# A change to a kernel

A Trainium2 kernel in raw Bass. Each change is traced through the code before it is run; then its result is given, and at the end why.

## The inputs

From the reference program:

~~~python
kernel_name = 'mk_adaln_ffn_d1_seqx_r4_50c2d7'
_drawn_inputs = setup_inputs
def setup_inputs(seed: int=0):
    np.random.seed(seed)
    _w = jnp.asarray
    def _rec_inputs():
        import jax
        import jax.numpy as jnp
        _rk = jax.random.key(seed)
        x = -1.394e-06 + 0.9999 * jax.random.normal(jax.random.fold_in(_rk, 1), (16, 256, 512), jnp.float32)
        _lenS = 256 - jax.random.randint(jax.random.fold_in(_rk, 7), (16,), 0, max(1, 256 // 4) + 1, jnp.int32)
        _lenS2 = 256 - jax.random.randint(jax.random.fold_in(_rk, 8), (16,), 0, max(1, 256 // 4) + 1, jnp.int32)
        cond_2048 = -0.00499425 + 1.0058 * jax.random.normal(jax.random.fold_in(_rk, 11), (16, 512), jnp.float32)
        return (x, cond_2048)
    x, cond_2048 = _rec_inputs()
    def _L0_cond_setup():
        import jax, jax.numpy as jnp
        import numpy as np
        B, T, D = (16, 128, 512)
        key = jax.random.key(seed)
        k0, k1, k2, k3 = jax.random.split(key, 4)
        scale = 1.0 / np.sqrt(D)
        return {'initial_state': jax.random.normal(k0, (B, D), jnp.float32), 'inputs': jax.random.normal(k1, (B, T, D), jnp.float32), 'W_ih': jax.random.normal(k2, (D, 3 * D), jnp.float32) * scale, 'W_hh': jax.random.normal(k3, (D, 3 * D), jnp.float32) * scale, 'b_ih': jnp.zeros((3 * D,), jnp.float32), 'b_hh': jnp.zeros((3 * D,), jnp.float32)}
    _L0_cond_all = _L0_cond_setup()
    _L0_cond_in = {k: v for k, v in _L0_cond_all.items() if k in ('W_ih', 'W_hh', 'b_ih', 'b_hh')}
    del _L0_cond_all
    def _L0_ffn_setup():
        import jax, jax.numpy as jnp
        import numpy as np
        NUM_EXPERTS = 16
        C = 1.0
        key = jax.random.key(seed)
        k1, k2, k3 = jax.random.split(key, 3)
        b, s, h = (4, 512, 512)
        return {'x': jax.random.normal(k1, (b, s, h), dtype=jnp.float32), 'router_w': jax.random.normal(k2, (h, NUM_EXPERTS), dtype=jnp.float32) * 0.02, 'router_b': jnp.zeros((NUM_EXPERTS,), dtype=jnp.float32), 'expert_w': jax.random.normal(k3, (h, h), dtype=jnp.float32) * 0.02, 'expert_b': jnp.zeros((h,), dtype=jnp.float32)}
    _L0_ffn_all = _L0_ffn_setup()
    _L0_ffn_in = {k: v for k, v in _L0_ffn_all.items() if k in ('router_w', 'router_b', 'expert_w', 'expert_b')}
    del _L0_ffn_all
    return {'x': x, 'cond_2048': cond_2048, 'L0_cond_W_ih': _L0_cond_in['W_ih'], 'L0_cond_W_hh': _L0_cond_in['W_hh'], 'L0_cond_b_ih': _L0_cond_in['b_ih'], 'L0_cond_b_hh': _L0_cond_in['b_hh'], 'L0_ffn_router_w': _L0_ffn_in['router_w'], 'L0_ffn_router_b': _L0_ffn_in['router_b'], 'L0_ffn_expert_w': _L0_ffn_in['expert_w'], 'L0_ffn_expert_b': _L0_ffn_in['expert_b']}
def setup_inputs(seed=0):
    import zlib
    import numpy as np
    out = dict(_drawn_inputs(seed))
    spreads = {'L0_cond_b_ih': (0.0, 0.8),
     'L0_cond_b_hh': (0.0, 0.8),
     'L0_ffn_router_b': (0.0, 0.8),
     'L0_ffn_expert_b': (0.0, 0.718)}
    factors = {'cond_2048': 8.0, 'L0_cond_W_hh': 4.561, 'L0_ffn_router_w': 3.627}
    for name, (base, spread) in spreads.items():
        noise = np.random.default_rng([zlib.crc32(name.encode()), seed]).standard_normal(out[name].shape)
        drawn = base * np.exp(spread * noise) if base else spread * noise
        out[name] = jnp.asarray(drawn.astype(out[name].dtype))
    for name, factor in factors.items():
        out[name] = (out[name] * factor).astype(out[name].dtype)
    return out
~~~

## The kernel

This version passes the check below. Parts that the changes do not touch are left out, as marked.

~~~python
import concourse.bass as bass
from concourse import mybir
from contextlib import ExitStack
def gru_expert_choice_kernel(nc, x, cond, w_ih, w_hh, b_ih, b_hh, router_w, router_b, expert_w, expert_b, out):
    F32, F16, BF16, U16 = mybir.dt.float32, mybir.dt.float16, mybir.dt.bfloat16, mybir.dt.uint16
    ALU = mybir.AluOpType
    ACT = mybir.ActivationFunctionType
    AX = mybir.AxisListType
    B, T, D = x.shape
    NE = router_w.shape[1]
    P = 128
    Q = 32
    J = P // Q
    K = D // P
    KH = K // 2
    G = 3
    S = Q // B
    TT = P // B
    NT = T // TT
    NB = T // S
    CAP = (B * T) // NE
    NG = 4
    NI = P // NE
    QUAD = 4
    SEG = B * NG
    HC = KH * Q
    IN, R_, Z_, HN = 0, HC, 2 * HC, 3 * HC
    GC = 4 * HC
    PAIRS = 3
    GROUP = 2 * S
    GROUPS = T // GROUP
    UPPER_ROUNDS, LOWER_ROUNDS = 14 // 2, 16 // 2
    XS = 16
    SOFT_AT, EXP_AT = [4, 5, 6, 12, 13, 14, 15], 7
    PAD = P
    IN_LOOP = 12
    UNITS = K * 4
    FIRST = 18
# ... lines 39 to 50 stand in the diff
    x_rows = x.rearrange("b (n t) d -> n b t d", t=TT)
    out_rows = out.rearrange("b (n t) d -> n b t d", t=TT)
    ctx = ExitStack()
    with ctx:
        def sb(name, shape, dt=F32):
            return ctx.enter_context(nc.sbuf_tensor(name, shape, dt))
        def pb(name, shape):
            return ctx.enter_context(nc.psum_tensor(name, shape, F32))
        def sem(name):
            return ctx.enter_context(nc.semaphore(name))
        whh = sb("whh", [P, K, G, D])
        wih = sb("wih", [P, K, 1 + G, D])
        we = sb("we", [P, K, D])
        wr = sb("wr", [P, 2, K, Q])
        be = sb("be", [P, D])
        br = sb("br", [P, 1])
        bias = sb("bias", [P, 2, GC])
        zeros = sb("zeros", [P, SEG])
        zeros16 = sb("zeros16", [P, D], BF16)
        warm = sb("warm", [P, 2])
        x_in = sb("x_in", [P, 2, D])
        xT = sb("xT", [P, 2, K, P])
        xS = sb("xS", [P, 2, 4, KH, 2, Q])
        w_sums = sb("w_sums", [P, 2, KH, G, D // 2])
        p5 = sb("p5", [P, HN])
        p7 = sb("p7", [P, HN])
        tok = sb("tok", [P, PAD + NT * D])
        half_h = sb("half_h", [P, K, B])
# ... lines 79 to 82 left out
        zT = [sb(f"zT{a}", [P, KH, Q]) for a in range(2)]
        nT = [sb(f"nT{a}", [P, KH, Q]) for a in range(2)]
        z_h = [sb(f"z_h{a}", [P, KH, B]) for a in range(2)]
        new_n = [sb(f"new_n{a}", [P, KH, B]) for a in range(2)]
        def tile(n):
            return tok[:, PAD + n * D:PAD + (n + 1) * D]
        x_first = tile(NT - 2)
        h0 = tile(NT - 3)[0:B, :]
        h0_t = tile(NT - 1)[:, 0:K * B]
        ident = tile(NT - 4)[:, 0:P]
        ones = tile(NT - 4)[0:1, P:P + Q]
        bih, bhh = (tok[0:1, PAD + n * D:PAD + (n + G) * D].rearrange("p (g c) -> p g c", g=G) for n in (NT - 8, NT - 12))
        xs = sb("xs", [P, XS, D])
        def xs_tile(n):
            late = n - XS
            if late < 0:
                return xs[:, n, :]
            if late < K * G:
                return whh[:, late // G, late % G, :]
# ... lines 102 to 109 stand in the diff
        upper = upper_bits[:, :]
        by_token_scores = sb("by_token_scores", [P, P])
        scores = by_token_scores[:, :].rearrange("p (n e) -> p n e", e=NE)
        same_expert = sb("same_expert", [P, P], F16)
        before = sb("before", [P, P], F16)
        group_of = sb("group_of", [P, NI])
        row = sb("row", [P, P // NE])
        row_inv = sb("row_inv", [P, P // NE])
        thr_upper = sb("thr_upper", [P, 1])
        thr_lower = sb("thr_lower", [P, 1])
        thr = sb("thr", [P, 1])
        target = sb("target", [P, 3])
        cand = sb("cand", [P, 3])
# ... lines 123 to 146 stand in the diff
        whh_loaded = [sem(f"whh_loaded{kc}") for kc in range(K)]
        b_loaded = sem("b_loaded")
        ffn_w_loaded = sem("ffn_w_loaded")
        start_zeroed = sem("start_zeroed")
        ones_ready = sem("ones_ready")
        ident_ready = sem("ident_ready")
        zeros16_ready = sem("zeros16_ready")
        pad_cleared = sem("pad_cleared")
        wih_turned = sem("wih_turned")
# ... lines 156 to 197 left out
        ffn_stored = sem("ffn_stored")
        log_done = sem("log_done")
        soft = sem("soft")
        log_taken = sem("log_taken")
        soft_exp = sem("soft_exp")
        shifted = sem("shifted")
        cand_ready = sem("cand_ready")
        cnt_own = sem("cnt_own")
        cnt_all = sem("cnt_all")
# ... lines 207 to 212 stand in the diff
        R_summed = sem("R_summed")
        chosen_ready = sem("chosen_ready")
        weight_done = sem("weight_done")
        xs_loaded = [sem(f"xs_loaded{p}") for p in range(4)]
        out_ready = sem("out_ready")
        stored = sem("stored")
        ctx.enter_context(nc.allow_low_precision(reason="whole numbers of at most D, exact in float16"))
        block = ctx.enter_context(nc.Block())
        @block.sync
        def _(sp):
            def load_x(n):
                for i in range(J):
                    for r in range(S):
                        rows = slice(Q * i + B * r, Q * i + B * (r + 1))
                        sp.dma_start(x_in[rows, n % 2, :].rearrange("p (jk c) -> p jk c", c=Q),
                                     x_blocks[n, i, r]).then_inc(x_loaded[n % 2], 16)
            sp.dma_start(x_first, x_rows[0]).then_inc(first_loaded, 16)
            for kc in range(K):
                sp.dma_start(wih[:, kc, 1:, :].rearrange("p g d -> p (g d)"),
# ... lines 232 to 241 left out
            for i in range(NI):
# ... lines 243 to 245 left out
            def load_xs(n):
                sp.dma_start(xs_tile(n), x_rows[n]).then_inc(xs_loaded[n // 8], 16)
            for n in range(2, NT):
# ... lines 249 to 257 left out
            sp.wait_ge(gh_done[1], T)
            for n in range(XS, NT):
                if n > XS:
                    sp.wait_ge(cnt_all, n - XS)
                load_xs(n)
            for i in range(0, NT, 2):
                sp.wait_ge(out_ready, i + 1)
                sp.dma_start(out_rows[OUT_ORDER[i]], tile(OUT_ORDER[i])).then_inc(stored, 16)
            sp.wait_ge(stored, NT * 16)
# ... lines 267 to 300 left out
        def _(act):
            act.dma_start(bih[:, 0, :], b_ih.rearrange("(o g c) -> o g c", o=1, g=G)[:, 2]).then_inc(b_loaded, 16)
            act.dma_start(bih[:, 1:, :], b_ih.rearrange("(o g c) -> o g c", o=1, g=G)[:, 0:2]).then_inc(b_loaded, 16)
            act.dma_start(bhh, b_hh.rearrange("(o g c) -> o g c", o=1, g=G)).then_inc(b_loaded, 16)
# ... lines 305 to 311 left out
            def begin_group(g):
                preset_hn(gates[2 * g % PAIRS][1], 1)
                preset_bank(gates[2 * g % PAIRS][0], 0).then_inc(first_preset, 1)
# ... lines 315 to 318 left out
            def copy_p6(g):
                third, fourth = gates[(2 * g + 1) % PAIRS]
# ... lines 321 to 325 left out
                nc.scalar.activation(third[:, IN:HN], gates[2 * g % PAIRS][1][:, IN:HN], ACT.Copy).then_inc(p6_copied, 1)
            def take_p5(g):
                act.wait_ge(p5_done, g)
                nc.scalar.activation(p5[:, :], gates[(2 * g + 1) % PAIRS][1][:, IN:HN], ACT.Copy).then_inc(p5_taken, 1)
            def take_p7(g):
                act.wait_ge(p7_done, g)
                nc.scalar.activation(p7[:, :], gates[(2 * g + 1) % PAIRS][0][:, IN:HN], ACT.Copy).then_inc(p7_taken, 1)
            def tanh_rz(t, a):
                act.wait_ge(gh_done[a], t + 1)
                nc.scalar.activation(th[a][:, :, :].rearrange("p g c -> p (g c)"), gates[t // S % PAIRS][a][:, R_:HN], ACT.Tanh,
# ... lines 336 to 339 left out
            def preset_ffn(n):
                earlier = [m for m in range(min(n, IN_PSUM)) if bank(m) is bank(n)]
                if earlier:
                    act.wait_ge(ffn_stored, earlier[-1] + 1)
                nc.scalar.activation(bank(n)[:, :], be[:, :], ACT.Copy).then_inc(ffn_preset, 1)
            def store_ffn(n):
                act.wait_ge(ffn_done, n + 1)
                act.wait_ge(log_done, n // QUAD + 1)
                nc.scalar.activation(tile(n), bank(n)[:, :], ACT.Copy).then_inc(ffn_stored, 1)
# ... lines 349 to 352 left out
            for a in range(2):
                nc.scalar.activation(bias[:, a, :], gates[0][a][:, 0:GC], ACT.Copy).then_inc(bias_ready, 1)
            act.wait_ge(bias_ready, 2)
            for a in range(2):
                preset_bank(gates[1][a], a).then_inc(preset[a], 1)
            act.wait_ge(h0_ready, 1)
            begin_group(1)
            for t in range(T):
# ... lines 361 to 375 left out
                if t % (2 * QUAD * TT) == EXP_AT and t >= 2 * QUAD * TT:
                    exp_scores(t // (2 * QUAD * TT) - 1)
# ... lines 378 to 384 left out
                if t == T - GROUP - 1:
                    preset_ffn(IN_LOOP)
                    preset_ffn(IN_LOOP + 1)
                if t == T - GROUP + 1:
                    preset_ffn(IN_LOOP + 2)
                    preset_ffn(IN_LOOP + 3)
                    store_ffn(IN_LOOP - 1)
                    preset_ffn(IN_LOOP + 4)
            preset_ffn(IN_LOOP + 5)
            exp_scores(NG - 1)
            def count_third(r, key):
# ... lines 396 to 409 stand in the diff
            for i in range(NT):
                if OUT_ORDER[i] >= IN_PSUM and OUT_ORDER[i] + BANKS < NT:
                    act.wait_ge(out_ready, i + 1)
                    preset_ffn(OUT_ORDER[i] + BANKS)
                if i % 2:
                    act.wait_ge(out_ready, i + 1)
                    act.dma_start(out_rows[OUT_ORDER[i]], tile(OUT_ORDER[i])).then_inc(stored, 16)
        @block.tensor
        def _(pe):
            def by_tile(w, kc, a):
                return w[:, kc, 0:G, a * HC * J:(a + 1) * HC * J].rearrange("p g (k j c) -> p j g k c", j=J, c=Q)
            def project(q, a, kc):
                for j in range(J):
                    mm = nc.tensor.matmul(gates[q][a][Q * j:Q * (j + 1), IN:HN].rearrange("b (g k c) -> b g k c", g=G, k=KH),
                                          xT[:, 0, kc, Q * q:Q * (q + 1)], by_tile(wih, kc, a)[:, j],
                                          start=False, stop=(kc == K - 1), skip_group_check=True)
                return mm
            def product(ps, rows, columns):
                for k in range(KH):
                    for j in range(J):
                        mm = nc.tensor.matmul(ps[Q * j:Q * (j + 1), IN:HN].rearrange("b (g k c) -> b g k c", g=G, k=KH),
                                              rows(k), columns(k, j), start=False, stop=(k == KH - 1), skip_group_check=True)
                return mm
            def part(half, a):
                return lambda k, j: by_tile(wih, half * KH + k, a)[:, j]
            def t3(k, j):
                return wih[:, 0:G, G, k * HC * J:(k + 1) * HC * J].rearrange("p g (k j c) -> p j g k c", j=J, c=Q)[:, j]
            def w_sum(i):
                return lambda k, j: w_sums[:, i, k, :, :].rearrange("p g (k j c) -> p j g k c", j=J, c=Q)[:, j]
            def x_part(g, block, half):
                n, first = g // 2, (g % 2 * 2 + block) * Q
                return lambda k: xT[:, n % 2, half * KH + k, first:first + Q]
            def x_sum(g, i):
                return lambda k: xS[:, g // 2 % 2, i - 1, k, g % 2, :]
            def products(t):
                g, s = t // GROUP + 1, t % GROUP
                if s == 0 and g > 1:
                    pe.wait_ge(p7_added, g - 1)
                    product(gates[(2 * g - 1) % PAIRS][0], x_part(g - 1, 1, 1), w_sum(1))
                if g == GROUPS:
                    return
                first, second = gates[2 * g % PAIRS]
                third, fourth = gates[(2 * g + 1) % PAIRS]
# ... lines 453 to 466 left out
                if s == 3:
                    pe.wait_ge(p6_copied, g)
                    pe.wait_ge(xS_ready, g // 2 * 4 + 4)
                    product(third, x_sum(g, 3), t3).then_inc(p7_done, 1)
                    pe.wait_ge(p5_added, g)
                    product(second, x_sum(g, 4), part(1, 1))
            def recurrent(t, a, kc):
                s = t % S
                rows = B if s == 0 else Q
                if t == 0:
                    columns = h0_t[:, kc * B:(kc + 1) * B]
# ... lines 478 to 480 left out
                for j in range(J):
                    mm = nc.tensor.matmul(gates[t // S % PAIRS][a][Q * j:Q * j + rows, R_:GC].rearrange("b (g k c) -> b g k c", g=G, k=KH),
                                          columns, by_tile(whh, kc, a)[:, j],
                                          start=False, stop=(kc == K - 1), skip_group_check=True)
                if kc == K - 1:
                    mm.then_inc(gh_done[a], 1)
# ... lines 487 to 508 left out
            def expert(units, widest=1):
                nonlocal unit
                last = min(unit + units, NT * UNITS)
                while unit < last:
                    n, kc, quarter = unit // UNITS, unit % UNITS // 4, unit % 4
                    width = widest if quarter == 0 and unit + widest <= last else 1
                    unit += width
                    cols = slice(quarter * P, (quarter + width) * P)
                    if kc == 0 and quarter == 0:
                        pe.wait_ge(ffn_preset, n + 1)
                    for j in range(J):
                        mm = nc.tensor.matmul(bank(n)[Q * j:Q * (j + 1), cols], tile(n)[:, kc * P + Q * j:kc * P + Q * (j + 1)],
                                              we[:, kc, cols], start=False, stop=(kc == K - 1), skip_group_check=True)
                    if kc == K - 1 and quarter + width == 4:
                        mm.then_inc(ffn_done, 1)
            def router(quad):
# ... lines 525 to 527 left out
                for kc in range(K):
                    if quad == NT // QUAD - 1 and kc % KH == 0:
                        pe.wait_ge(h_ready[kc // KH], T)
                    for j in range(J):
                        mm = nc.tensor.matmul(log_ps[Q * j:Q * (j + 1), g, :], wr[:, hi, kc, :],
                                              tile(quad * QUAD + j)[:, kc * P:(kc + 1) * P],
                                              start=False, stop=(kc == K - 1), skip_group_check=True)
                mm.then_inc(log_done, 1)
            def set_bits(ps):
                for j in range(J):
                    mm = nc.tensor.matmul(ps[Q * j:Q * (j + 1), :], zeros16[:, 0:Q], zeros16[:, :], start=True, stop=True,
                                          skip_group_check=True)
                return mm
            pe.wait_ge(zeros16_ready, 1)
            for ps in (ffn_ps, gates[2][0], gates[0][0], gates[0][1], gates[1][0], gates[1][1], gates[2][1],
                       log_ps[:, :, :].rearrange("p g c -> p (g c)")):
                set_bits(ps)
            pe.wait_ge(ident_ready, 1)
            pe.wait_ge(first_loaded, 16)
            for k in range(K):
                mm = nc.tensor.matmul(ffn_ps[:, k * P:(k + 1) * P], x_first[:, k * P:(k + 1) * P], ident,
                                      start=False, stop=True, skip_group_check=True)
            mm.then_inc(x_first_turned, 1)
            pe.wait_ge(h0_loaded, 16)
            for k in range(K):
                mm = nc.tensor.matmul(gates[2][0][:, k * B:(k + 1) * B], h0[:, k * P:(k + 1) * P], ident[0:B, 0:B],
                                      start=False, stop=True, skip_group_check=True)
            mm.then_inc(h0_turned, 1)
            pe.wait_ge(ones_ready, 1)
            pe.wait_ge(b_loaded, 3 * 16)
            for a in range(2):
                for b, first in ((bih, IN), (bhh, R_)):
                    for j in range(J):
                        mm = nc.tensor.matmul(gates[0][a][Q * j:Q * (j + 1), first:first + G * HC]
                                              .rearrange("b (g k c) -> b g k c", g=G, k=KH), ones,
                                              b[:, :, a * HC * J:(a + 1) * HC * J].rearrange("p g (k j c) -> p j g k c", j=J, c=Q)[:, j],
                                              start=False, stop=(b is bhh), skip_group_check=True)
            mm.then_inc(bias_summed, 1)
            pe.wait_ge(xT_ready, K)
            for q in range(2):
                for a in range(2):
                    pe.wait_ge(bias_ready if q == 0 else preset[a], a + 1 if q == 0 else 1)
                for kc in range(K):
                    pe.wait_ge(wih_turned, kc + 1)
                    for a in range(2):
                        mm = project(q, a, kc)
                    if q == 1 and kc == KH - 1:
                        mm.then_inc(plain_used, 1)
            pe.wait_ge(pad_cleared, 1)
            for t in range(T):
# ... lines 578 to 580 left out
                if t and t % (QUAD * TT) == 0:
                    if t == QUAD * TT:
                        pe.wait_ge(log_biased, 1)
                    router(t // (QUAD * TT) - 1)
                products(t)
                if t >= T - GROUP:
                    expert(LAST_UNITS[t % GROUP])
                elif t >= FIRST and t % GROUP == FIRST % GROUP:
                    expert(PORTIONS[(t - FIRST) // GROUP % len(PORTIONS)])
# ... lines 590 to 622 stand in the diff
            V = nc.vector
            V.memset(zeros16[:, :], 0.0).then_inc(zeros16_ready, 1)
            V.memset(warm[:, :], 0.0).then_inc(start_zeroed, 1)
            V.memset(wr[:, :, :, :], 0.0).then_inc(start_zeroed, 1)
            V.memset(zeros[:, :], 0.0)
            def turn_x(n, k):
                if k == 0:
                    dve.wait_ge(x_loaded[n % 2], (n + 1) // 2 * X_DMAS)
                V.transpose(xT[:, n % 2, k, :].rearrange("p (r j b) -> p j r b", r=S, j=J),
                            x_in[:, n % 2, :].rearrange("p (j k c) -> p k j c", j=J, k=K)[:, k]).then_inc(xT_ready, 1)
            def sum_x(n, i):
                by_part = xT[:, n % 2, :, :].rearrange("p (half k) (g block q) -> p half block k g q", half=2, g=2, block=2)
                a11, a21, a12, a22 = (by_part[:, half, block] for half in range(2) for block in range(2))
                s1, s2 = (xS[:, n % 2, c] for c in range(2))
                in0, in1, op = {1: (a21, a22, ALU.add), 2: (s1, a11, ALU.subtract), 3: (a11, a21, ALU.subtract),
                                4: (a12, s2, ALU.subtract)}[i]
# ... lines 639 to 643 left out
            def add_p5(g):
                dve.wait_ge(p5_taken, g)
                second = gates[2 * g % PAIRS][1]
                V.tensor_tensor(second[:, IN:HN], second[:, IN:HN], p5[:, :], ALU.add).then_inc(p5_added, 1)
            def add_p7(g):
                dve.wait_ge(p7_taken, g)
                fourth = gates[(2 * g + 1) % PAIRS][1]
                V.tensor_tensor(fourth[:, IN:HN], fourth[:, IN:HN], p7[:, :], ALU.add).then_inc(p7_added, 1)
            dve.wait_ge(x_first_turned, 1)
            for k in range(K):
                V.tensor_copy(xT[:, 0, k, :].rearrange("p (t b) -> p b t", t=TT),
                              ffn_ps[:, k * P:(k + 1) * P].rearrange("p (b t) -> p b t", b=B)).then_inc(xT_ready, 1)
            dve.wait_ge(h0_turned, 1)
            V.tensor_copy(h0_t, gates[2][0][:, 0:K * B]).then_inc(h0_ready, 1)
            dve.wait_ge(h0_ready, 1)
            V.tensor_scalar(half_h[:, :, :], h0_t.rearrange("p (k b) -> p k b", k=K), 0.5, None, ALU.mult).then_inc(half_h_ready, 1)
            for kc in range(K):
                dve.wait_ge(wih_loaded[kc], 16)
                V.tensor_copy(wih[:, kc, 0, :], wih[:, kc, G, :]).then_inc(wih_turned, 1)
            for i in range(1, 5):
                sum_x(0, i)
            b11, b12, b21, b22 = (wih[:, half * KH:(half + 1) * KH, 0:G, a * HC * J:(a + 1) * HC * J]
                                  for half in range(2) for a in range(2))
            T3 = wih[:, 0:G, G, :].rearrange("p g (k c) -> p k g c", k=KH)
            dve.wait_ge(wih_turned, K)
            V.tensor_tensor(T3, b22, b12, ALU.subtract).then_inc(w_summed, 1)
            dve.wait_ge(w_summed, 1)
            V.tensor_tensor(w_sums[:, 0], T3, b11, ALU.add).then_inc(w_summed, 1)
            dve.wait_ge(w_summed, 2)
            V.tensor_tensor(w_sums[:, 1], b21, w_sums[:, 0], ALU.subtract).then_inc(w_summed, 1)
            dve.wait_ge(plain_used, 1)
            V.tensor_tensor(b12, b12, b11, ALU.subtract).then_inc(w_summed, 1)
# ... lines 676 to 678 left out
            V.tensor_tensor(bias[:, 1, IN:HN], bias[:, 1, IN:HN], bias[:, 0, IN:HN], ALU.subtract).then_inc(bias_turned, 1)
            def step(t):
                s = t % S
                rows = slice(s * B, (s + 1) * B)
                ps = gates[t // S % PAIRS]
                by_chunk = tile(t // TT).rearrange("p (k b t) -> p k b t", k=K, t=TT)[:, :, :, t % TT]
                chunks = [slice(a * KH, (a + 1) * KH) for a in range(2)]
                def take_r(a):
                    dve.wait_ge(th_ready[a], t + 1)
                    V.scalar_tensor_tensor(u[a][:, :], th[a][:, 0, :], 1.0, ps[a][:, HN:GC], ALU.add, ALU.mult).then_inc(u_ready[a], 1)
                def add_in(a):
                    dve.wait_ge(u_ready[a], t + 1)
                    V.scalar_tensor_tensor(v[a][:, :], u[a][:, :], 0.5, ps[a][:, IN:R_], ALU.mult, ALU.add).then_inc(v_ready[a], 1)
# ... lines 692 to 700 left out
                def take_n(a):
                    dve.wait_ge(nT_ready[a], t + 1)
                    V.scalar_tensor_tensor(new_n[a][:, :, :], zT[a][:, :, rows], 1.0, nT[a][:, :, rows],
                                           ALU.subtract, ALU.mult).then_inc(new_n_ready[a], 1)
                def new_state(a):
                    dve.wait_ge(new_n_ready[a], t + 1)
                    V.scalar_tensor_tensor(by_chunk[:, chunks[a]], new_n[a][:, :, :], -0.5, z_h[a][:, :, :],
                                           ALU.mult, ALU.add).then_inc(h_ready[a], 1)
# ... lines 709 to 723 left out
                if t + 1 < T:
                    V.tensor_scalar(half_h[:, :, :], by_chunk, 0.5, None, ALU.mult).then_inc(half_h_ready, 1)
            chain = 0
            def mark(ins):
                nonlocal chain
                chain += 1
                ins.then_inc(soft, 1)
                return chain
            def link(ins):
                mark(ins)
                dve.wait_ge(soft, chain)
            def soften(g, i):
                cols = slice(g * P, (g + 1) * P)
                def by_row(of):
                    return of[:, :].unsqueeze(2).broadcast_to([P, P // NE, NE])
                if chain:
                    dve.wait_ge(soft, chain)
                if i == 0:
                    dve.wait_ge(log_done, 2 * g + 2)
                    V.transpose(by_token_scores[:, :], log_ps[:, g, :]).then_inc(log_taken, 1)
# ... lines 744 to 746 left out
                if i == 2:
                    V.tensor_tensor(scores, scores, by_row(row), ALU.subtract).then_inc(shifted, 1)
# ... lines 749 to 755 left out
                if i == 6:
                    link(V.transpose(Sc[:, cols], by_token_scores[:, :]))
                    V.tensor_copy(upper[:, cols], S_halves[:, cols, 1]).then_inc(key_ready, 1)
            S_halves = Sc.bitcast(U16).rearrange("p (n two) -> p n two", two=2)
            def start_search(thr_part, rounds):
                V.memset(thr_part[:, :], 0.0)
                for c in range(3):
                    unit = float(1 << 2 * rounds - 2)
                    V.memset(steps[:, 0, c:c + 1], (unit, 2 * unit, -3 * unit)[c])
                    V.memset(steps[:, 0, 3 + c:4 + c], (unit, unit, -unit)[c])
                    last = V.memset(cand[:, c:c + 1], (unit, 2 * unit, 0.5 - 3 * unit)[c])
                last.then_inc(cand_ready, 1)
            V.memset(target[:, 0:2], float(CAP))
            V.memset(target[:, 2:3], float(2 * CAP - B * T))
            start_search(thr_upper, UPPER_ROUNDS)
            for t in range(T):
                n, tt = t // TT, t % TT
                step(t)
                if t == 2 * TT:
                    dve.wait_ge(ffn_w_loaded, FFN_LOADS)
                    V.tensor_scalar(log_ps[:, :, :], log_ps[:, :, :], br[:, 0:1], None, ALU.add).then_inc(log_biased, 1)
                at = tt - 2 if n == 0 else tt
                if n + 1 < NT and 0 <= at < 2:
                    turn_x(n + 1, 2 * at)
                    turn_x(n + 1, 2 * at + 1)
                if n + 1 < NT and n == 0 and 2 <= at < 4:
                    sum_x(n + 1, 2 * at - 3)
                    sum_x(n + 1, 2 * at - 2)
                if n + 1 < NT and n > 0 and 2 <= at < 6:
# ... lines 785 to 790 left out
                quarter, at = divmod(t, 2 * QUAD * TT)
                if quarter and at in SOFT_AT:
                    soften(quarter - 1, SOFT_AT.index(at))
            for i in range(len(SOFT_AT)):
                soften(NG - 1, i)
            dve.wait_ge(key_ready, NG)
            def count(key):
                for c in range(2):
                    last = V.tensor_scalar(junk[c], key, cand[:, c:c + 1], None, ALU.is_ge, ALU.add,
                                           accum_out=cnt[:, c:c + 1])
                last.then_inc(cnt_own, 1)
            def prepare(thr_part, new, moved):
                V.tensor_scalar(thr_away[:, :], thr_part[:, :], -1.0, 0.5, ALU.mult, ALU.add).then_inc(thr_turned, 1)
                V.tensor_scalar(steps[:, 1 - new, :], steps[:, new, :], 0.25, None, ALU.mult)
                V.scalar_tensor_tensor(base[:, 0:2], steps[:, new, 0:2], 0.25, thr_part[:, :].broadcast_to([P, 2]),
                                       ALU.mult, ALU.add)
                dve.wait_ge(thr_turned, moved + 1)
                V.scalar_tensor_tensor(base[:, 2:3], steps[:, new, 2:3], 0.25, thr_away[:, :], ALU.mult, ALU.add)
            def reach(r, moved):
                dve.wait_ge(cnt_all, r)
                V.scalar_tensor_tensor(reached[:, :], cnt_ps[:, 0:3], 1.0, target[:, :], ALU.mult, ALU.is_ge,
                                       accum_out=n_reached[:, :]).then_inc(reached_ready, 1)
                dve.wait_ge(reached_ready, moved + 1)
            def move(out_, thr_part, last_steps):
                V.scalar_tensor_tensor(out_, steps[:, last_steps, 3:4], n_reached[:, :], thr_part[:, :],
                                       ALU.mult, ALU.add).then_inc(thr_moved, 1)
            def refine(r, moved, thr_part, key, new, turned):
                reach(r, moved)
                V.scalar_tensor_tensor(cand[:, :], steps[:, 1 - new, 3:6], n_reached[:, :],
                                       base[:, :], ALU.mult, ALU.add).then_inc(cand_ready, 1)
                move(thr_part[:, :], thr_part, 1 - new)
                dve.wait_ge(cand_ready, moved + 2)
                count(key)
                dve.wait_ge(thr_moved, moved + 1)
                prepare(thr_part, new, turned)
            count(upper)
            prepare(thr_upper, 0, 0)
# ... lines 828 to 899 stand in the diff
    import numpy as _np
    import concourse.bacc as _bacc
    from concourse import mybir as _mybir
    from concourse.bass_utils import run_bass_kernel_spmd as _run
    nc = _bacc.Bacc("TRN2", target_bir_lowering=False, num_devices=1)
    arrays, args = {}, []
    for name in _INS:
        a = _np.ascontiguousarray(inputs[name])
        arrays[f"in_{name}"] = a
# ... lines 909 to 914 left out
~~~

## The check

Each version is built for the chip and then run in the instruction-level simulator with its race detector on. The run must end, and the outputs must be finite and agree with the reference within bounds. A version can fail by a data race, a semaphore race, a deadlock, NaN or inf, wrong values, a read of memory that it has not written, or a refusal by the build. The simulator fills memory that was never written with NaN and refuses most reads of bytes that still belong to an earlier tile.

## Change 1, to the kernel above

~~~diff
--- before.py
+++ after.py
@@ -39,12 +39,15 @@
     PORTIONS = [4, 3, 3, 3, 3]
     TURN = GROUP * len(PORTIONS)
     BANKS = 6
-    LAST_UNITS, SOFTMAX_UNITS, ROUND_UNITS, SHORT_UNITS = [3, 6, 6, 6], 20, 10, 4
+    LAST_UNITS, SOFTMAX_UNITS, ROUND_UNITS = [3, 6, 6, 6], 21, 10
+    BEYOND_UNITS, TIE_UNITS = [[7, 5], [7, 4]], 8
     EVACUATED = 9
     IN_PSUM = IN_LOOP + EVACUATED
-    PSUM_PLACES = [0, 1, 2, 3, 4, 9, 14, 18, 22, 27, 31]
+    PSUM_PLACES = [0, 1, 2, 3, 4, 7, 12, 16, 21, 26, 31]
     stored_tiles, psum_tiles = iter(range(IN_PSUM)), iter(range(IN_PSUM, NT))
     OUT_ORDER = [next(psum_tiles if i in PSUM_PLACES else stored_tiles) for i in range(NT)]
+    QUARTERS = [2, 3, 0, 1]
+    FAR = 8192.0
     FFN_LOADS = (3 + NI + K) * 16
     X_DMAS = J * S * 16
     x_blocks = x.rearrange("b (n r j) (k i c) -> n i r b (j k) c", j=J, r=S, k=K, i=J)
@@ -102,8 +105,12 @@
             return w_sums[:, :, :, :, :].rearrange("p s k g c -> p (s k g c)")[:, (late - K * G) * D:(late - K * G + 1) * D]
         free = [wih[:, c // G, c % G, :] for c in range(G * K)]
         chosen, above, tie, prefix, rank = (free[c] for c in range(5))
+        columns_of_wih = wih[:, :, :, :].rearrange("p k g c -> p (k g c)")
+        no_prefix = columns_of_wih[:, (1 + G) * D - 1:(1 + G) * D]
+        prefix_ends = columns_of_wih[:, (1 + G) * D + TT - 1:(2 + G) * D:TT]
+        prefix_starts = columns_of_wih[:, (1 + G) * D - 1:(2 + G) * D - 1:TT]
         lower = free[7].bitcast(U16)[:, 0:D]
-        junk = [free[9].bitcast(U16)[:, 0:D], free[10].bitcast(U16)[:, 0:D], free[11].bitcast(U16)[:, 0:D]]
+        junk = [free[9].bitcast(U16)[:, 0:D], free[10].bitcast(U16)[:, 0:D], free[11].bitcast(U16)[:, 0:D], free[8].bitcast(U16)[:, 0:D]]
         scores_by_expert = sb("scores_by_expert", [P, D])
         Sc = scores_by_expert[:, :]
         upper_bits = sb("upper_bits", [P, D], U16)
@@ -123,24 +130,27 @@
         steps = sb("steps", [P, 2, 6])
         base = sb("base", [P, 3])
         thr_away = sb("thr_away", [P, 1])
+        beyond = sb("beyond", [P, 1])
         cnt = sb("cnt", [P, 3], F16)
+        cnt_beyond = sb("cnt_beyond", [P, 2], F16)
         reached = sb("reached", [P, 3])
         n_reached = sb("n_reached", [P, 1])
+        need_base = sb("need_base", [P, 1])
         need = sb("need", [P, 1])
         R = sb("R", [P, SEG], F16)
-        others = sb("others", [P, SEG])
+        others = sb("others", [P, 1 + SEG])
         scan_b = sb("scan_b", [P, SEG])
-        offset = sb("offset", [P, SEG])
         fit = sb("fit", [P, SEG])
         weight = sb("weight", [P, NG, NI])
         gates = [[pb(f"gates{pair}{a}", [P, D]) for a in range(2)] for pair in range(PAIRS)]
         ffn_ps = pb("ffn_ps", [P, D])
         log_ps = pb("log_ps", [P, NG, P])
         ffn_ring = [gates[2][0], gates[2][1], gates[0][0], gates[0][1], ffn_ps, gates[1][0]]
-        cnt_ps = log_ps[:, 0, :]
+        cnt_ps = log_ps[:, 0, 0:3]
         R_total_ps = gates[1][1][:, 0:SEG]
         R_before_ps = gates[1][1][:, SEG:2 * SEG]
         weight_ps = gates[1][1][:, 2 * SEG:2 * SEG + NG * NI]
+        cnt_beyond_ps = [gates[1][1][:, 2 * SEG + NG * NI:2 * SEG + NG * NI + 1], log_ps[:, 0, 3:4]]
         def bank(n):
             return ffn_ps if n < IN_LOOP else ffn_ring[(n - IN_LOOP) % BANKS]
         wih_loaded = [sem(f"wih_loaded{kc}") for kc in range(K)]
@@ -207,6 +217,7 @@
         thr_moved = sem("thr_moved")
         thr_turned = sem("thr_turned")
         key_ready = sem("key_ready")
+        beyond_ready = sem("beyond_ready")
         cnt_act = sem("cnt_act")
         reached_ready = sem("reached_ready")
         R_ready = sem("R_ready")
@@ -396,14 +407,22 @@
                 act.wait_ge(cand_ready, r)
                 nc.scalar.activation(junk[2], key, ACT.Sign, bias=cand[:, 2:3],
                                      accum_out=cnt[:, 2:3]).then_inc(cnt_act, 1)
+            def count_beyond(half, key):
+                act.wait_ge(beyond_ready, half + 1)
+                nc.scalar.activation(junk[3], key, ACT.Sign, bias=beyond[:, :],
+                                     accum_out=cnt_beyond[:, half:half + 1]).then_inc(cnt_act, 1)
             for r in range(1, UPPER_ROUNDS + LOWER_ROUNDS + 1):
-                if r == 1 or r == UPPER_ROUNDS + 1:
-                    act.wait_ge(key_ready, NG if r == 1 else NG + 1)
+                if r == 1:
+                    act.wait_ge(key_ready, NG)
+                if r == UPPER_ROUNDS + 1:
+                    count_beyond(0, upper)
+                    act.wait_ge(key_ready, NG + 1)
                 count_third(r, upper if r <= UPPER_ROUNDS else lower)
                 if r % 2:
                     store_ffn(IN_LOOP + r // 2)
                 else:
                     preset_ffn(IN_LOOP + BANKS + r // 2 - 1)
+            count_beyond(1, lower)
             preset_ffn(IN_LOOP + EVACUATED + BANKS - 2)
             store_ffn(IN_PSUM - 1)
             preset_ffn(IN_PSUM + BANKS - 1)
@@ -590,33 +609,41 @@
             expert(2)
             router(NT // QUAD - 1)
             expert(SOFTMAX_UNITS)
-            def sum_counts(own, third=None):
-                if third is not None:
-                    pe.wait_ge(cnt_act, third)
-                pe.wait_ge(cnt_own, own)
-                c = 1 if third is None else 3
-                nc.tensor.matmul(cnt_ps[:, 0:c], same_expert[:, :], cnt[:, 0:c],
-                                 start=True, stop=True).then_inc(cnt_all, 1)
+            def sum_by_expert(ps, of, mask=same_expert):
+                for j in range(J):
+                    mm = nc.tensor.matmul(ps[Q * j:Q * (j + 1), :], mask[:, Q * j:Q * (j + 1)], of,
+                                          start=True, stop=True, skip_group_check=True)
+                return mm
+            def sum_counts(r, third):
+                pe.wait_ge(cnt_act, third)
+                pe.wait_ge(cnt_own, r)
+                sum_by_expert(cnt_ps, cnt[:, :]).then_inc(cnt_all, 1)
+            def sum_beyond(half, counted):
+                expert(BEYOND_UNITS[half][0], widest=4)
+                pe.wait_ge(cnt_act, counted)
+                sum_by_expert(cnt_beyond_ps[half], cnt_beyond[:, half:half + 1]).then_inc(cnt_all, 1)
+                expert(BEYOND_UNITS[half][1], widest=4)
             pe.wait_ge(masks_ready, 1)
-            for r in range(1, UPPER_ROUNDS + 1):
+            for r in range(1, UPPER_ROUNDS):
                 sum_counts(r, r)
-                expert(ROUND_UNITS if r < UPPER_ROUNDS else SHORT_UNITS)
-            sum_counts(UPPER_ROUNDS + 1)
-            expert(ROUND_UNITS)
-            for r in range(UPPER_ROUNDS + 2, UPPER_ROUNDS + LOWER_ROUNDS + 2):
-                sum_counts(r, r - 1)
-                expert(ROUND_UNITS if r < UPPER_ROUNDS + LOWER_ROUNDS + 1 else SHORT_UNITS)
-            sum_counts(UPPER_ROUNDS + LOWER_ROUNDS + 2)
-            expert(SHORT_UNITS)
+                expert(ROUND_UNITS, widest=4)
+            sum_counts(UPPER_ROUNDS, UPPER_ROUNDS)
+            sum_beyond(0, UPPER_ROUNDS + 1)
+            for r in range(UPPER_ROUNDS + 1, UPPER_ROUNDS + LOWER_ROUNDS):
+                sum_counts(r, r + 1)
+                expert(ROUND_UNITS, widest=4)
+            sum_counts(UPPER_ROUNDS + LOWER_ROUNDS, UPPER_ROUNDS + LOWER_ROUNDS + 1)
+            sum_beyond(1, UPPER_ROUNDS + LOWER_ROUNDS + 2)
             pe.wait_ge(R_ready, 1)
-            nc.tensor.matmul(R_total_ps, same_expert[:, :], R[:, :], start=True, stop=True)
-            nc.tensor.matmul(R_before_ps, before[:, :], R[:, :], start=True, stop=True).then_inc(R_summed, 1)
-            expert(ROUND_UNITS + SHORT_UNITS)
-            for g in range(NG):
-                pe.wait_ge(chosen_ready, g + 1)
-                mm = nc.tensor.matmul(weight_ps[:, g * NI:(g + 1) * NI], chosen[:, g * P:(g + 1) * P],
-                                      group_of[:, :], start=True, stop=True, skip_group_check=True)
-            mm.then_inc(weight_done, 1)
+            sum_by_expert(R_total_ps, R[:, :])
+            sum_by_expert(R_before_ps, R[:, :], before).then_inc(R_summed, 1)
+            expert(TIE_UNITS, widest=4)
+            for i, g in enumerate(QUARTERS):
+                pe.wait_ge(chosen_ready, i + 1)
+                for j in range(J):
+                    mm = nc.tensor.matmul(weight_ps[Q * j:Q * (j + 1), g * NI:(g + 1) * NI], chosen[:, g * P + Q * j:g * P + Q * (j + 1)],
+                                          group_of[:, :], start=True, stop=True, skip_group_check=True)
+                mm.then_inc(weight_done, 1)
             expert(NT * UNITS, widest=4)
         @block.vector
         def _(dve):
@@ -828,72 +855,102 @@
             with dve.Fori(0, (UPPER_ROUNDS - 1) // 2) as q:
                 refine(q * 2 + 1, q * 2, thr_upper, upper, 1, q * 2 + 1)
                 refine(q * 2 + 2, q * 2 + 1, thr_upper, upper, 0, q * 2 + 2)
+            def move_beyond(last_steps):
+                V.scalar_tensor_tensor(beyond[:, :], steps[:, last_steps, 5:6], n_reached[:, :], beyond[:, :],
+                                       ALU.mult, ALU.add).then_inc(beyond_ready, 1)
+            def start_beyond(turned):
+                dve.wait_ge(thr_turned, turned)
+                link(V.tensor_scalar(beyond[:, :], thr_away[:, :], -1.0, None, ALU.add))
+            start_beyond(UPPER_ROUNDS)
             reach(UPPER_ROUNDS, UPPER_ROUNDS - 1)
             move(thr_upper[:, :], thr_upper, 0)
+            move_beyond(0)
             dve.wait_ge(thr_moved, UPPER_ROUNDS)
-            V.tensor_scalar(junk[0], upper, thr_upper[:, :], None, ALU.is_gt, ALU.add,
-                            accum_out=cnt[:, 0:1]).then_inc(cnt_own, 1)
-            V.tensor_copy(thr[:, :].bitcast(U16)[:, 1:2], thr_upper[:, :])
-            start_search(thr_lower, LOWER_ROUNDS)
             V.scalar_tensor_tensor(lower, upper, thr_upper[:, :], S_halves[:, :, 0], ALU.is_equal, ALU.mult)\
                 .then_inc(key_ready, 1)
-            dve.wait_ge(cnt_all, UPPER_ROUNDS + 1)
-            V.tensor_scalar(target[:, 0:2], cnt_ps[:, 0:1].broadcast_to([P, 2]), -1.0, float(CAP), ALU.mult, ALU.add)
-            V.tensor_scalar(target[:, 2:3], cnt_ps[:, 0:1], -2.0, float(2 * CAP - B * T), ALU.mult, ALU.add)
+            V.tensor_copy(thr[:, :].bitcast(U16)[:, 1:2], thr_upper[:, :])
+            dve.wait_ge(beyond_ready, 1)
+            start_search(thr_lower, LOWER_ROUNDS)
+            V.memset(no_prefix, 0.0)
+            V.memset(others[:, 0:1], 0.0)
+            dve.wait_ge(cand_ready, UPPER_ROUNDS + 1)
             dve.wait_ge(key_ready, NG + 1)
             count(lower)
             prepare(thr_lower, 0, UPPER_ROUNDS)
+            N = float(B * T)
+            dve.wait_ge(cnt_all, UPPER_ROUNDS + 1)
+            above_half = cnt_beyond_ps[0]
+            V.tensor_scalar(target[:, 0:2], above_half.broadcast_to([P, 2]), -0.5, CAP - 0.5 * N, ALU.mult, ALU.add)
+            V.tensor_scalar(target[:, 2:3], above_half, -1.0, 2 * CAP - 2 * N, ALU.mult, ALU.add)
+            V.tensor_scalar(need_base[:, :], above_half, -0.5, CAP - N + FAR, ALU.mult, ALU.add)
             LOW = UPPER_ROUNDS + 2
             with dve.Fori(0, (LOWER_ROUNDS - 1) // 2) as q:
                 refine(q * 2 + LOW, q * 2 + UPPER_ROUNDS, thr_lower, lower, 1, q * 2 + UPPER_ROUNDS + 1)
                 refine(q * 2 + LOW + 1, q * 2 + UPPER_ROUNDS + 1, thr_lower, lower, 0, q * 2 + UPPER_ROUNDS + 2)
             ALL_ROUNDS = UPPER_ROUNDS + LOWER_ROUNDS
             refine(ALL_ROUNDS, ALL_ROUNDS - 2, thr_lower, lower, 1, ALL_ROUNDS - 1)
+            start_beyond(ALL_ROUNDS)
             reach(ALL_ROUNDS + 1, ALL_ROUNDS - 1)
             move(thr[:, :].bitcast(U16)[:, 0:1], thr_lower, 1)
+            move_beyond(1)
             dve.wait_ge(thr_moved, ALL_ROUNDS)
             by_token = "p (b g t) -> p b g t"
             S_by_token = Sc.rearrange("p (g b t) -> p b g t", g=NG, b=B)
-            V.tensor_scalar(above, Sc, thr[:, :], None, ALU.is_gt, ALU.add, accum_out=cnt[:, 0:1]).then_inc(cnt_own, 1)
             link(V.tensor_scalar(tie.rearrange(by_token, b=B, g=NG), S_by_token, thr[:, :], None, ALU.is_equal))
-            V.tensor_reduce(R[:, :], tie.rearrange("p (s t) -> p s t", s=SEG), AX.X, ALU.add).then_inc(R_ready, 1)
-            prefix_set = mark(V.tensor_tensor_scan(prefix, tie, zeros16[:, :], 0.0, ALU.add, ALU.add))
+            link(V.tensor_tensor_scan(prefix, tie, zeros16[:, :], 0.0, ALU.add, ALU.add))
+            V.tensor_tensor(R[:, :], prefix_ends, prefix_starts, ALU.subtract).then_inc(R_ready, 1)
+            mark(V.scalar_tensor_tensor(rank, tie, FAR, prefix, ALU.mult, ALU.add))
             dve.wait_ge(cnt_all, ALL_ROUNDS + 2)
-            V.tensor_scalar(need[:, :], cnt_ps[:, 0:1], -1.0, float(CAP), ALU.mult, ALU.add)
+            mark(V.tensor_scalar(need[:, :], cnt_beyond_ps[1], -0.5, need_base[:, :], ALU.mult, ALU.add))
+            for p in range(4):
+                dve.wait_ge(xs_loaded[p], 8 * 16)
             dve.wait_ge(R_ready, 1)
             dve.wait_ge(R_summed, 1)
-            others_set = mark(V.tensor_tensor(others[:, :], R_total_ps, R[:, :], ALU.subtract))
-            dve.wait_ge(soft, prefix_set)
-            mark(V.tensor_tensor(rank, prefix, tie, ALU.mult))
-            dve.wait_ge(soft, others_set)
-            scan_set = mark(V.tensor_tensor_scan(scan_b[:, :], others[:, :], zeros[:, :], 0.0, ALU.add, ALU.add))
+            link(V.tensor_tensor(others[:, 1:], R_total_ps, R[:, :], ALU.subtract))
+            link(V.tensor_tensor_scan(scan_b[:, :], zeros[:, :], others[:, 0:SEG], need[:, 0:1], ALU.add, ALU.subtract))
+            link(V.tensor_tensor(fit[:, :], scan_b[:, :], R_before_ps, ALU.subtract))
             mark(V.scalar_tensor_tensor(above, Sc, thr[:, :], Sc, ALU.is_ge, ALU.mult))
-            dve.wait_ge(soft, scan_set)
-            link(V.tensor_tensor(offset[:, :], scan_b[:, :], others[:, :], ALU.subtract))
-            link(V.scalar_tensor_tensor(offset[:, :], offset[:, :], need[:, :], R_before_ps,
-                                        ALU.subtract, ALU.add))
-            link(V.tensor_scalar(fit[:, :], offset[:, :], -1.0, 0.0, ALU.mult, ALU.max))
-            link(V.tensor_tensor(prefix.rearrange("p (s t) -> p s t", s=SEG), rank.rearrange("p (s t) -> p s t", s=SEG),
-                                 fit[:, :].unsqueeze(2).broadcast_to([P, SEG, TT]), ALU.is_le))
-            fits = prefix.rearrange("p (b g t) -> p g b t", b=B, g=NG)
-            for g in range(NG):
+            fits = prefix.rearrange(by_token, b=B, g=NG)
+            ranks = rank.rearrange(by_token, b=B, g=NG)
+            fit_by_token = fit[:, :].rearrange("p (b g) -> p b g", b=B)
+            fits_set = {}
+            def compare(g):
+                fits_set[g] = mark(V.tensor_tensor(fits[:, :, g], ranks[:, :, g],
+                                                   fit_by_token[:, :, g].unsqueeze(2).broadcast_to([P, B, TT]), ALU.is_le))
+            def choose(g):
+                dve.wait_ge(soft, fits_set[g])
                 cols = slice(g * P, (g + 1) * P)
                 V.tensor_tensor(chosen[:, cols].rearrange("p (b t) -> p b t", b=B),
-                                above[:, cols].rearrange("p (b t) -> p b t", b=B), fits[:, g],
+                                above[:, cols].rearrange("p (b t) -> p b t", b=B), fits[:, :, g],
                                 ALU.mult).then_inc(chosen_ready, 1)
-            dve.wait_ge(weight_done, 1)
-            link(V.tensor_copy(weight[:, :, :], weight_ps.rearrange("p (g i) -> p g i", g=NG)))
-            for p in range(4):
-                dve.wait_ge(xs_loaded[p], 8 * 16)
-            for n in OUT_ORDER:
+            def take_weights(places):
+                dve.wait_ge(weight_done, places.stop)
+                g = min(QUARTERS[places])
+                link(V.tensor_copy(weight[:, g:g + 2, :], weight_ps.rearrange("p (g i) -> p g i", g=NG)[:, g:g + 2, :]))
+            def add_x(i):
+                n = OUT_ORDER[i]
                 if n < IN_PSUM:
                     dve.wait_ge(ffn_stored, n + 1)
                 else:
                     dve.wait_ge(ffn_done, n + 1)
-                g, i = n // 8, 2 * (n % QUAD) + n // QUAD % 2
-                V.scalar_tensor_tensor(tile(n), tile(n) if n < IN_PSUM else bank(n)[:, :], weight[:, g, i:i + 1],
+                g, column = n // 8, 2 * (n % QUAD) + n // QUAD % 2
+                V.scalar_tensor_tensor(tile(n), tile(n) if n < IN_PSUM else bank(n)[:, :], weight[:, g, column:column + 1],
                                        xs_tile(n),
                                        ALU.mult, ALU.add).then_inc(out_ready, 1)
+            compare(QUARTERS[0])
+            compare(QUARTERS[1])
+            choose(QUARTERS[0])
+            choose(QUARTERS[1])
+            compare(QUARTERS[2])
+            compare(QUARTERS[3])
+            take_weights(slice(0, 2))
+            add_x(0)
+            choose(QUARTERS[2])
+            choose(QUARTERS[3])
+            add_x(1)
+            take_weights(slice(2, 4))
+            for i in range(2, NT):
+                add_x(i)
 _INS = ["x", "cond_2048", "L0_cond_W_ih", "L0_cond_W_hh", "L0_cond_b_ih", "L0_cond_b_hh", "L0_ffn_router_w",
         "L0_ffn_router_b", "L0_ffn_expert_w", "L0_ffn_expert_b"]
 def kernel(**inputs):
~~~

### Trace

1. Hunks in order.
- Constants: `SHORT_UNITS` goes; `SOFTMAX_UNITS` 21, `BEYOND_UNITS`, `TIE_UNITS`, new `PSUM_PLACES`, `QUARTERS`, `FAR`.
- Views of `wih`: `no_prefix`, `prefix_ends`, `prefix_starts`, `junk[3]`.
- Tensors: `beyond`, `cnt_beyond`, `need_base`; `others` one column wider; `offset` gone; `cnt_ps` 3 columns; `cnt_beyond_ps` in `gates[1][1]` and `log_ps`.
- Semaphore `beyond_ready`.
- ACT: `count_beyond` after the upper and the lower rounds.
- PE: counts, tie sums and weights as four 32-column matmuls; `sum_beyond`; `weight_done` per quarter.
- DVE: `start_beyond`, `move_beyond`; a reordered start of the lower search; new tie arithmetic; `compare`/`choose`/`take_weights` by quarter.

2. Views. D=512, G=3, TT=8, SEG=64. `prefix = free[3]` is `wih[:, 1, 0, :]`, flat 2048..2559. `prefix_ends` is 2055, 2063, ..., 2559 and `prefix_starts` is 2047, 2055, ..., 2551: 64 each, differing by one segment. Column 2047 is the last of `wih[:, 0, 3, :]`, memset by `V.memset(no_prefix, 0.0)` after the last products. Late `xs` tiles use `whh` and `w_sums`, so nothing reloads it. `free[8]` has no other printed use.

3. Semaphore totals.
- `cnt_all`: upper 1..7, beyond 8, lower 9..16, beyond 17. DVE waits `UPPER_ROUNDS + 1` = 8, `ALL_ROUNDS + 1` = 16 and `ALL_ROUNDS + 2` = 17.
- `cnt_act`: 7, 8, 9..16, 17. `sum_counts(r, r + 1)` asks 9 at r=8; the last asks 16; `sum_beyond(1, ...)` asks 17.
- `cnt_own`: 1+6=7 upper, then 1+6+1=8 lower, total 15; the last `sum_counts` asks 15.
- `cand_ready`: 7, then 8, then 15. `thr_turned`: 7 and 15 at the two `start_beyond` calls. `thr_moved`: 7 and 15.
All agree.

4. Can PE, ACT and DVE lock up? PE units before the rounds: 59 loop portions give 189, plus 21, plus 2, plus 21, so 233. Upper: 293, then 300 and 305. Lower: 375, then 382 and 386; ties 394. Tile 18 (unit 288) needs its preset, made by ACT at r=2; tile 19 (304) at r=4; tile 24 (384) at r=14. ACT's `store_ffn(14)` at r=5 needs unit 240, reached in round 1 at 243. At the end `OUT_ORDER` opens 21, 22, 23, 24, 25, 0, 1, 26; `add_x(0)` needs tile 21 (unit 352) and `add_x(1)` tile 22 (368), both complete. Tile 27's preset waits for `out_ready` 1. No cycle.

5. PSUM collisions. `log_ps` is written for the second beyond count after `cnt_act` 17, hence after `beyond_ready` 2, which follows DVE's read of `cnt_ps`. In `gates[1][1]`, the second pair of weight matmuls waits `chosen_ready` 3, and `choose(QUARTERS[2])` comes after the linked first `take_weights`. The Trainium skill says that `first_mm` clears bits, not data, so finished columns survive. Closed.

6. Arithmetic. `beyond` = (0.5 − thr) − 1, moved by −unit·n, so Sign(key + beyond) sums to 2·above − 4096 per expert. The target −0.5s + CAP − 0.5N follows, as does 2CAP − s − 2N for the Sign column. `need` is FAR plus places left. `scan_b` starts at `need` and subtracts `others[:, 0:SEG]`, whose first column is zero, giving an exclusive sum if op0 combines data0 with the state and op1 then subtracts data1. Ties have rank FAR + prefix; other tokens at most 512, below the minimum `fit`, which stays above 4096. Right.

7. Same-engine reads on DVE. The Trainium skill states that the pipeline drain does not make a same-engine read-after-write safe and that a semaphore does. The code waits accordingly, even with operations between: `thr_away` is marked `thr_turned`, two operations follow, and only then `dve.wait_ge(thr_turned, moved + 1)`. Each new write is checked the same way.
- `beyond`: `link` in `start_beyond`, so `move_beyond` is ordered.
- `steps`, `thr_lower` and `cand` after `start_search`: the new `dve.wait_ge(cand_ready, UPPER_ROUNDS + 1)`.
- `others[:, 0:1]` and `no_prefix`: memset before `count(lower)`, whose `cnt_own` leads to `cnt_all` 9, waited before any use.
- `rank`, `need`, `fit`, `fits`: covered by later `link` waits or `fits_set`.

8. `target` is left. Before the change its order was: two `V.tensor_scalar` writes of `target`, then `count(lower)` with `cnt_own`, then `reach` waiting `cnt_all`. That count was issued after the writes, so the wait ordered them. Now the order is: `count(lower)` (`cnt_own` 8), `prepare`, `dve.wait_ge(cnt_all, UPPER_ROUNDS + 1)`, the two writes of `target`, the write of `need_base`, then the loop. None of those three carries `then_inc` or `mark`.

First trip: `refine(LOW, 7, ...)` calls `reach(9, 7)`, which waits `cnt_all` ≥ 9 and reads `target[:, :]` in `scalar_tensor_tensor`. Does 9 depend on the writes? PE's `sum_counts(8, 9)` waits `cnt_act` 9, raised by ACT's `count_third(8)` after `cand_ready` 8 and `key_ready` 5, and `cnt_own` 8. All of these come from DVE instructions issued before the `target` writes. PE's earlier `cnt_all` 8 also precedes them. `reached_ready` is raised only by the reading instruction itself. No chain remains.

9. Could something else order it? One DVE operation (`need_base`) stands between the last write and the read; the Trainium skill reports that one intervening operation removed stale data in its measurement, but that is an observation about values, not a semaphore, and this file waits explicitly across two intervening operations. The loop entry adds only sequencer work in the printed code. Later trips are ordered, since `cnt_all` 10 needs a `cnt_own` issued after the writes. So only the first lower round is exposed.

10. Remaining operands. Each `tensor_tensor` with PSUM has one PSUM input. `cnt_beyond` in float16 holds whole numbers within ±512, under the low-precision allowance. `need[:, 0:1]` as the scan's initial value is a `[P, 1]` pointer; the Trainium skill does not say whether the builder takes one there, which leaves a small doubt.

11. Weighing. Counts, banks and arithmetic close. The one place with no closing line is the first lower `reach`, reading `target` just after unmarked writes on the same engine, because `count(lower)` now comes before them. Values would probably be right in time, but a detector that goes by semaphores finds two unordered accesses in SBUF. The forecast is a data race on `target`; the doubt is whether the detector accepts in-order issue with an operation between.

Verdict before the run: it fails with a data race (chance of passing: 27 in 100).

### Result

The version failed with a data race.

~~~text
RaceCondition: Single-core race (core 0)
READ(target) without proper synchronization with prior op WRITE(target) which is DVE instruction #4366, but this READ is only synchronized with DVE instructions through #4362.
Prior Instruction I-26865 : DVE TensorScalarPtr wait:S[cnt_all]>=8 out=[dt.float32@target_set:[[3, 128], [1, 2]]] in=[dt.float32@gates11_set+160:[[512, 128], [0, 2]], -0.5, -1792] op0=AluOpType.mult reverse0=False op1=AluOpType.add reverse1=False apply_transpose=False is_tensor_scalar_addr=False is_scalar_tensor_tensor=False is_tensor_tensor_scan=False negate_second_output=False 
Current Instruction I-26878 : DVE TensorScalarPtr wait:S[cnt_all]>=R[DVE_tmp_26875] out=[dt.float32@reached_set:[[3, 128], [1, 3]], dt.float32@n_reached_set:[[1, 128], [1, 1]]] in=[dt.float32@log_ps_set:[[512, 128], [1, 3]], 1, dt.float32@target_set:[[3, 128], [1, 3]]] op0=AluOpType.mult reverse0=False op1=AluOpType.is_ge reverse1=False apply_transpose=False is_tensor_scalar_addr=False is_scalar_tensor_tensor=True is_tensor_tensor_scan=False negate_second_output=False  update:S[reached_ready]++1
~~~

## Trying a fix

Step 8 found this fault: the unsynchronised write, I-26865 (DVE #4366), is its first `target` write, and the read, I-26878, its first lower `reach`. A repair needs a DVE completion wait behind the target writes; placed on `need_base`, one link covers all three.

~~~diff
--- before.py
+++ after.py
@@ -883,5 +883,5 @@
             V.tensor_scalar(target[:, 0:2], above_half.broadcast_to([P, 2]), -0.5, CAP - 0.5 * N, ALU.mult, ALU.add)
             V.tensor_scalar(target[:, 2:3], above_half, -1.0, 2 * CAP - 2 * N, ALU.mult, ALU.add)
-            V.tensor_scalar(need_base[:, :], above_half, -0.5, CAP - N + FAR, ALU.mult, ALU.add)
+            link(V.tensor_scalar(need_base[:, :], above_half, -0.5, CAP - N + FAR, ALU.mult, ALU.add))
             LOW = UPPER_ROUNDS + 2
             with dve.Fori(0, (LOWER_ROUNDS - 1) // 2) as q:
~~~

The wait on `soft` covers the `need_base` write and, by in-order completion, both `target` writes before the loop reads them. `chain` stays exact: `link` runs once, outside `Fori`, and `refine` never touches `soft`. No engine waits on DVE to let that instruction finish, so no cycle appears. The remaining risk is a second fault in the tie arithmetic or quarter weights, which the stopped run may not have reached. Chance of passing: 83 in 100.

The patched version passed the check.

The patched version passed, which confirms that a completion wait behind the `target` writes clears the race and that no further fault stops the run; it was not run on a chip. The patch cures the fault and keeps the whole change. DVE now also waits for `need_base`, which `need` reads only after the lower rounds. A wait on DVE's own completion is not the only repair: issuing `count(lower)` after the `target` writes, as before the change, would also order them, but it takes back the new order.

## Why change 1 failed

The deciding rule comes from the message and the file's own waits: on DVE, program order does not order a write before a later read; a wait or an explicit drain must. Before the change, `count(lower)` followed the `target` writes, so `cnt_all` 9 covered them.

On a chip, harm is unlikely: the Trainium skill measured that one intervening DVE operation removes stale reads, and `need_base` stands between. It reports no guarantee, and this read was not run on a chip.

The trace in hindsight. Step 8 decided it. Step 11's doubt about a detector accepting issue order is settled: two operations stand between the reported write and the read, and it still objected. Step 10 left open whether the scan takes `need[:, 0:1]` as initial value; the patched version keeps that line and passes, so the build accepts it. The unit counts of step 4 recount: 189 + 21 + 2 + 21 = 233 before the rounds, 394 after the ties. Step 8 passed over the `thr_turned` wait inside `prepare`, which covers only up to the `thr_away` write, still ahead of `target`.

To carry over. When a change moves a counting or signalling operation ahead of unmarked writes on the same DVE queue, check whether some wait ahead of the read still depends on an increment raised by the last of those writes or by a DVE operation issued after it.
